# A change to a kernel

A Trainium2 kernel in Tile. Each change is traced through the code before it is run; then its result is given, and at the end why.

## The inputs

From the reference program:

~~~python
kernel_name = 'mk_decoder_preln_d1_seqx_r4_682b52'
~~~

The reference program's inputs, by name, type and shape:

~~~text
x: float32 [8, 512, 256]
ctx_1024: float32 [8, 64, 256]
mask_BxSxS2_if1: int32 [8, 512, 64]
L0_attn_w_qkv: float32 [768, 256]
L0_attn_w_out: float32 [256, 256]
L0_xattn_Wq: float32 [256, 256]
L0_xattn_bq: float32 [256]
L0_xattn_Wk: float32 [256, 256]
L0_xattn_bk: float32 [256]
L0_xattn_Wv: float32 [256, 256]
L0_xattn_bv: float32 [256]
L0_xattn_Wo: float32 [256, 256]
L0_xattn_bo: float32 [256]
L0_ffn_Wqkv: float32 [768, 256]
L0_ffn_bqkv: float32 [768]
L0_ffn_Wo: float32 [256, 256]
L0_ffn_bo: float32 [256]
L0_ffn_g1: float32 [256]
L0_ffn_be1: float32 [256]
L0_ffn_g2: float32 [256]
L0_ffn_be2: float32 [256]
L0_ffn_Wg: float32 [8, 256]
L0_ffn_W1: float32 [8, 256, 1024]
L0_ffn_b1: float32 [8, 1024]
L0_ffn_W2: float32 [8, 1024, 256]
L0_ffn_b2: float32 [8, 256]
~~~

## The kernel

This version passes the check below.

~~~python
from contextlib import ExitStack, contextmanager
import concourse.bass as bass
import concourse.tile as tile
from concourse import mybir
from concourse._compat import with_exitstack
F32 = mybir.dt.float32
I32 = mybir.dt.int32
BF16 = mybir.dt.bfloat16
AF = mybir.ActivationFunctionType
ALU = mybir.AluOpType
AX = mybir.AxisListType
PSUM = bass.MemoryType.PSUM
B, S, D = 8, 512, 256
P = 128
NC = S // P
H, HD = 16, 16
NKC = 64
PRE = 16
FH, FHD = 4, 64
E, DF = 8, 1024
NFC = DF // P
GP = P // B
NG = 4
NBLK = S // (GP * NG)
EPS = 1e-5
NEG = -1e30
NGRP = S // GP
NT = (B * S + E * (P - 1)) // P
ROW = 2 * D + 1
FAR = 1 << 20
C_ID, C_CUR, C_TRI, C_BM, C_FM, C_REP, C_REV, C_MISC = (0, 128, 256, 512, 768, 896, 1024, 1032)
C_LT, C_TOK, C_POS, C_TILE, C_128, C_SCAN, C_E4 = (1036, 1164, 1196, 1236, 1276, 1308, 1372)
C_H32, C_OF32, C_SELX, C_QUAD = (1380, 1636, 1892, 2148)
C_N = 2152
@contextmanager
def in_order(tc):
    traced = tc.nc.cur_bb.bb.instructions
    before = len(traced)
    yield
    et = mybir.EngineType
    last = {et.PE: None, et.DVE: None, et.Activation: None, et.Pool: None}
    for i in list(traced)[before:]:
        if i.engine in last:
            if last[i.engine] is not None:
                tc.add_manual_dep(
                    i,
                    last[i.engine].name,
                    mybir.DependencyInfo(mybir.DependencyClass.NoSync, mybir.DependencyReason.DATA),
                    reason="in_order",
                )
            last[i.engine] = i
def in_steps(works):
    step = 0
    works = sorted(works, key=lambda w: w[0])
    active = []
    while works or active:
        while works and works[0][0] <= step:
            active.insert(0, works.pop(0)[1])
        for w in list(active):
            if next(w, StopIteration) is StopIteration:
                active.remove(w)
        step += 1
@with_exitstack
def decoder_kernel(ctx: ExitStack, tc: tile.TileContext, a: dict, out: bass.AP):
    nc = tc.nc
    dram = ctx.enter_context(tc.tile_pool(name="dram", bufs=1, space=bass.MemoryType.DRAM))
    const = ctx.enter_context(tc.tile_pool(name="const", bufs=1))
    small = ctx.enter_context(tc.tile_pool(name="small", bufs=4))
    x2d = dram.tile([B, S, D], F32, name="x2d")
    rows_d = dram.tile([E * B * S, ROW], I32, name="rows_d")
    cst = const.tile([P, C_N], F32, name="cst")
    nc.sync.dma_start(cst, a["consts"])
    ident = cst[:, C_ID : C_ID + P]
    blk = cst[:, C_BM : C_BM + P]
    mask_e = cst[:, C_MISC : C_MISC + 1]
    mask_o = cst[:, C_MISC + 1 : C_MISC + 2]
    upto_q = const.tile([P, P], I32, name="upto_q")
    nc.vector.tensor_copy(upto_q, cst[:, C_TRI : C_TRI + P])
    upto_k = cst[:, C_TRI + P : C_TRI + 2 * P]
    nhalf = const.tile([P, NG], F32, name="nhalf")
    nc.gpsimd.memset(nhalf, -0.5)
    def row_bcast(pool, name):
        t = pool.tile([P, D], F32, name="bc_" + name)
        nc.sync.dma_start(t, a[name].partition_broadcast(P))
        return t
    def col(pool, ap, n, name):
        t = pool.tile([P, n], F32, name="col_" + name)
        nc.sync.dma_start(t, ap.rearrange("(c p) -> p c", p=P), allow_slow_non_contiguous=True)
        return t
    def weights(pool, name):
        n = a[name].shape[1]
        t = pool.tile([P, 2, n], F32, name="w_" + name)
        nc.sync.dma_start(t, a[name].rearrange("(k p) o -> p k o", p=P))
        return t
    def layernorm(dst, src):
        st = small.tile([P, NG, 6], F32, tag="st")
        mv = small.tile([P, NG, 2], F32, tag="mv")
        rs = small.tile([P, NG], F32, tag="rs")
        for i in range(NG):
            nc.vector.bn_stats(st[:, i, :], src[:, i, :])
        for i in range(NG):
            nc.vector.bn_aggr(mv[:, i, :], st[:, i, :])
        nc.vector.tensor_scalar(rs, mv[:, :, 1], EPS, None, ALU.add)
        nc.gpsimd.tensor_tensor(rs, rs, nhalf, ALU.pow)
        for i in range(NG):
            nc.vector.tensor_scalar(
                dst[:, i, :], src[:, i, :], mv[:, i, 0:1], rs[:, i : i + 1], ALU.subtract, ALU.mult
            )
    def transposed(dst, src, pool):
        for hf in range(2):
            ps = pool.tile([P, NG, P], F32, tag="m")
            for i in range(NG):
                nc.tensor.transpose(ps[:, i, :], src[:, i, hf * P : (hf + 1) * P], ident)
            if hf == 0:
                nc.vector.tensor_copy(dst[:, hf, :], ps.rearrange("p i t -> p (i t)"))
            else:
                nc.scalar.copy(dst[:, hf, :], ps.rearrange("p i t -> p (i t)"))
    def project(ps, w, o0, xT):
        for k in range(2):
            nc.tensor.matmul(ps, w[:, k, o0 : o0 + P], xT[:, k, :], start=k == 0, stop=k == 1)
    def project_rows(ps, w, o0, xT, t0):
        for k in range(2):
            nc.tensor.matmul(
                ps, xT[:, k, t0 : t0 + P], w[:, k, o0 : o0 + D], start=k == 0, stop=k == 1
            )
    with ExitStack() as p1:
        ps_a = p1.enter_context(tc.tile_pool(name="ps_a", bufs=2, space=PSUM))
        ps_m = p1.enter_context(tc.tile_pool(name="ps_m", bufs=4, space=PSUM))
        wp = p1.enter_context(tc.tile_pool(name="wp1", bufs=1))
        act = p1.enter_context(tc.tile_pool(name="act", bufs=2))
        one = p1.enter_context(tc.tile_pool(name="one", bufs=1))
        sp = p1.enter_context(tc.tile_pool(name="sp", bufs=4))
        ptp = p1.enter_context(tc.tile_pool(name="ptp", bufs=2))
        tmp = p1.enter_context(tc.tile_pool(name="tmp", bufs=4))
        wqkv = weights(wp, "wqkv")
        wout = weights(wp, "wout")
        xwk = weights(wp, "xwk")
        xwv = weights(wp, "xwv")
        xwq = weights(wp, "xwq")
        xwo = weights(wp, "xwo")
        xbk = col(wp, a["xbk"], 2, "xbk")
        xbq = col(wp, a["xbq"], 2, "xbq")
        xbv = row_bcast(wp, "xbv")
        xbo = row_bcast(wp, "xbo")
        ident_b = wp.tile([P, P], BF16, name="ident_b")
        nc.vector.tensor_copy(ident_b, ident)
        twice_b = wp.tile([NKC, 2, NKC], BF16, name="twice_b")
        nc.vector.tensor_copy(
            twice_b, cst[:NKC, C_ID : C_ID + NKC].unsqueeze(1).to_broadcast([NKC, 2, NKC])
        )
        selx_b = wp.tile([P, 2, P], BF16, name="selx_b")
        nc.vector.tensor_copy(
            selx_b, cst[:, C_SELX : C_SELX + 2 * P].rearrange("p (f k) -> p f k", f=2)
        )
        nxs = []
        for i in range(2):
            nxs.append(wp.tile([P, 2, 4, 32], BF16, name=f"nx{i}"))
            nc.gpsimd.memset(nxs[i], 0.0)
        heads32 = cst[:, C_H32 : C_H32 + 8 * 32].rearrange("p (j h) -> p j h", j=8)
        of32 = cst[:, C_OF32 : C_OF32 + 2 * P].rearrange("p (f d) -> p f d", f=2)
        kc = wp.tile([P, 2, B, 2, NKC], F32, name="kc")
        vc = wp.tile([P, B, H // 2, 2 * HD], F32, name="vc")
        nc.gpsimd.memset(vc, 0.0)
        ctxT = one.tile([P, 2, B * NKC], F32, tag="xT", name="ctxT")
        nc.sync.dma_start(ctxT, a["ctxT"].rearrange("(k p) t -> p k t", p=P))
        for hf in range(2):
            ps = ps_m.tile([P, 512], F32, tag="m")
            project(ps, xwk, hf * P, ctxT)
            for r, mask in enumerate((mask_e, mask_o)):
                nc.vector.tensor_scalar(
                    kc[:, hf, :, r, :],
                    ps.rearrange("p (b k) -> p b k", k=NKC),
                    xbk[:, hf : hf + 1],
                    mask,
                    ALU.add,
                    ALU.mult,
                )
        for b in range(B):
            ps = ps_m.tile([P, 512], F32, tag="m")
            for r in range(2):
                for k in range(2):
                    nc.tensor.matmul(
                        ps[r * 64 : (r + 1) * 64, :D],
                        ctxT[:, k, b * NKC : (b + 1) * NKC],
                        xwv[:, k, :],
                        start=k == 0,
                        stop=k == 1,
                    )
            for r in range(2):
                rows = slice(r * 64, (r + 1) * 64)
                nc.vector.tensor_tensor(
                    vc[rows, b, :, r * HD : (r + 1) * HD],
                    ps[rows, :D].rearrange("p (j d) -> p j d", d=2 * HD)[:, :, r * HD : (r + 1) * HD],
                    xbv[rows].rearrange("p (j d) -> p j d", d=2 * HD)[:, :, r * HD : (r + 1) * HD],
                    ALU.add,
                )
        vzs = []
        for i in range(2):
            vzs.append(wp.tile([P, NC, 2, D], F32, name=f"vz{i}"))
            nc.gpsimd.memset(vzs[i], 0.0)
        rows = [slice(32 * j, 32 * j + 32) for j in range(4)]
        state = [{} for _ in range(B)]
        def self_projections(b):
            t = state[b]
            t["x"] = xb = act.tile([P, NC, D], F32, tag="xb", bufs=3, name=f"xb{b}")
            nc.sync.dma_start(xb, a["x"][b].rearrange("(c p) d -> p c d", p=P))
            yield
            xn = one.tile([P, NC, D], F32, tag="xn", name=f"xn{b}")
            layernorm(xn, xb)
            yield
            xT = one.tile([P, 2, S], F32, tag="xT", name=f"xT{b}")
            transposed(xT, xn, ps_m)
            yield
            t["q"] = qT = act.tile([P, 2, S], F32, tag="qT", name=f"qT{b}")
            for hf in range(2):
                ps = ps_m.tile([P, 512], F32, tag="m")
                project(ps, wqkv, hf * P, xT)
                nc.scalar.activation(qT[:, hf, :], ps, AF.Copy, scale=0.25)
            yield
            t["k"] = kz = act.tile([P, 2, 2, S], F32, tag="kz", name=f"kz{b}")
            for hf in range(2):
                ps = ps_m.tile([P, 512], F32, tag="m")
                project(ps, wqkv, D + hf * P, xT)
                nc.vector.tensor_scalar(kz[:, hf, 0, :], ps, mask_e, None, ALU.mult)
                nc.scalar.activation(kz[:, hf, 1, :], ps, AF.Copy, scale=mask_o)
            yield
            t["v"] = vz = vzs[b % 2]
            def of_heads(t, r):
                return t.rearrange("p c (j r d) -> p c j r d", r=2, d=HD)[:, :, :, r, :]
            for c2 in range(NC // 2):
                ps = ps_m.tile([P, 2, D], F32, tag="m")
                for i in range(2):
                    project_rows(ps[:, i, :], wqkv, 2 * D, xT, (2 * c2 + i) * P)
                vc2 = vz[:, 2 * c2 : 2 * c2 + 2]
                nc.vector.tensor_copy(of_heads(vc2[:, :, 0, :], 0), of_heads(ps, 0))
                nc.scalar.copy(of_heads(vc2[:, :, 1, :], 1), of_heads(ps, 1))
            yield
            t["dv"] = dz = act.tile([P, NC - 1, 2, D], F32, tag="dz", name=f"dz{b}")
            for c in range(1, NC):
                nc.gpsimd.tensor_tensor(dz[:, c - 1], vz[:, c], vz[:, c - 1], ALU.subtract)
            t["kg"] = kg = act.tile([P, 2, P], F32, tag="kg", name=f"kg{b}")
            t["vg"] = vg = act.tile([P, 2, P], F32, tag="vg", name=f"vg{b}")
            ps = ps_m.tile([P, 2, P], F32, tag="m")
            for hf in range(2):
                for r in range(2):
                    nc.tensor.matmul(
                        ps[:, hf, :],
                        cst[:PRE, C_REP : C_REP + P],
                        vz[:PRE, 0, r, hf * P : (hf + 1) * P],
                        start=r == 0,
                        stop=r == 1,
                    )
                nc.vector.tensor_tensor(
                    kg[:, hf, :].rearrange("p (j r k) -> p j r k", r=2, k=PRE),
                    kz[:, hf, :, :PRE].unsqueeze(1).to_broadcast([P, 4, 2, PRE]),
                    blk.rearrange("p (j r k) -> p j r k", r=2, k=PRE),
                    ALU.mult,
                )
            nc.vector.tensor_tensor(
                vg, ps, blk.unsqueeze(1).to_broadcast([P, 2, P]), ALU.mult
            )
            t["o"] = act.tile([P, 2, S], F32, tag="oT", name=f"oT{b}")
        def add_output(b, w, oT):
            xb = state[b]["x"]
            for c2 in range(NC // 2):
                ps = ps_m.tile([P, 2, D], F32, tag="m")
                for i in range(2):
                    project_rows(ps[:, i, :], w, 0, oT, (2 * c2 + i) * P)
                sl = xb[:, 2 * c2 : 2 * c2 + 2, :]
                nc.vector.tensor_tensor(sl, ps, sl, ALU.add)
        def self_output(b):
            add_output(b, wout, state[b]["o"])
            yield
        def self_heads(b, c, hf):
            t = state[b]
            qT, kz, vz, dz, kg, vg, oT = (t[k] for k in ("q", "k", "v", "dv", "kg", "vg", "o"))
            q0 = c * P
            nk = P if c == 0 else P + PRE
            s = sp.tile([P, 8, P + PRE], F32, tag="s")
            nw = 1 if c == 0 else 2
            ps = []
            for jj in range(2):
                tl = ps_a.tile([P, 2, 512], F32, tag="a", name=f"sc{jj}")
                ps.append(tl[:, :, : 2 * nw * P].rearrange("p j (r w k) -> p j r w k", r=2, w=nw))
            for j in range(4):
                nc.tensor.matmul(
                    ps[j // 2][:, j % 2].rearrange("p r w k -> p r (w k)"),
                    qT[rows[j], hf, q0 : q0 + P],
                    kz[rows[j], hf, :, q0 + P - nw * P : q0 + P],
                    start=True,
                    stop=True,
                )
            if c > 0:
                pq = ps_m.tile([P, 8, PRE], F32, tag="m", name="pq")
                nc.tensor.matmul(
                    pq.rearrange("p h k -> p (h k)"),
                    qT[:, hf, q0 : q0 + P],
                    kg[:, hf, :],
                    start=True,
                    stop=True,
                )
            for jj in range(2):
                s4 = s[:, 4 * jj : 4 * jj + 4, :P].rearrange("p (j r) k -> p j r k", r=2)
                if c == 0:
                    nc.vector.tensor_tensor(
                        s4,
                        ps[jj][:, :, :, 0, :],
                        cst[:, C_CUR : C_CUR + P].unsqueeze(1).unsqueeze(1).to_broadcast([P, 2, 2, P]),
                        ALU.add,
                    )
                else:
                    nc.scalar.copy(s4, ps[jj][:, :, :, 0, :])
                    nc.vector.copy_predicated(
                        s4,
                        upto_q.unsqueeze(1).unsqueeze(1).to_broadcast([P, 2, 2, P]),
                        ps[jj][:, :, :, 1, :],
                    )
            if c > 0:
                nc.scalar.copy(s[:, :, P:], pq)
            if c == 1:
                nc.gpsimd.tensor_tensor(
                    s[:PRE, :, :PRE],
                    s[:PRE, :, :PRE],
                    cst[:PRE, C_CUR : C_CUR + PRE].unsqueeze(1).to_broadcast([PRE, 8, PRE]),
                    ALU.add,
                )
            nm = tmp.tile([P, 8], F32, tag="nm")
            nc.vector.tensor_reduce(nm, s[:, :, :nk], AX.X, ALU.max, negate=True)
            yield
            sm = tmp.tile([P, 8], F32, tag="sm")
            for h in range(8):
                nc.scalar.activation(
                    s[:, h, :nk],
                    s[:, h, :nk],
                    AF.Exp,
                    bias=nm[:, h : h + 1],
                    accum_out=sm[:, h : h + 1],
                )
            yield
            if c:
                sg = tmp.tile([P, 8, PRE], F32, tag="sg")
                nc.gpsimd.tensor_copy(sg, s[:, :, P:])
            rc = tmp.tile([P, 8], F32, tag="rc")
            nc.vector.reciprocal(rc, sm)
            pT = ptp.tile([P, 8, P], F32, tag="pT")
            pc = ptp.tile([P, 8, P], F32, tag="pc", name="pc") if c else pT
            for jj in range(2):
                hs = slice(4 * jj, 4 * jj + 4)
                pt = ps_m.tile([P, 4, P], F32, tag="m", name="pt")
                for h in range(4):
                    nc.tensor.transpose(pt[:, h, :], s[:, 4 * jj + h, :P], ident)
                if jj == 0:
                    nc.vector.tensor_copy(pT[:, hs, :], pt)
                else:
                    nc.scalar.copy(pT[:, hs, :], pt)
                if c:
                    nc.gpsimd.tensor_tensor(
                        pc[:, hs, :],
                        pT[:, hs, :],
                        upto_k.unsqueeze(1).to_broadcast([P, 4, P]),
                        ALU.mult,
                    )
            rx = tmp.tile([P, 8, HD], F32, tag="rx")
            nc.gpsimd.tensor_copy(rx, rc.unsqueeze(2).to_broadcast([P, 8, HD]))
            if c:
                pg = ps_m.tile([P, P], F32, tag="m", name="pg")
                nc.tensor.transpose(pg, sg.rearrange("p h k -> p (h k)"), ident)
                pgT = tmp.tile([P, P], F32, tag="pgT")
                nc.vector.tensor_copy(pgT, pg)
            yield
            ar = ps_m.tile([P, 2, P], F32, tag="m", name="ar")
            av = ar[:, 0, :]
            if c:
                nc.tensor.matmul(av, vg[:, hf, :], pgT, start=True, stop=False, skip_group_check=True)
            terms = [(vz[:, c], pT)] if c == 0 else [(vz[:, c - 1], pT), (dz[:, c - 1], pc)]
            for i, (v, p) in enumerate(terms):
                for r in range(2):
                    for j in range(4):
                        cols = hf * P + 32 * j
                        nc.tensor.matmul(
                            av[rows[j], :],
                            v[:, r, cols : cols + 32],
                            p[:, 2 * j + r, :],
                            start=c == 0 and r == 0,
                            stop=i == len(terms) - 1 and r == 1,
                            skip_group_check=True,
                        )
            nc.tensor.matmul(
                ar[:, 1, :], rx.rearrange("p h d -> p (h d)"), ident, start=True, stop=True,
                skip_group_check=True,
            )
            rT = tmp.tile([P, P], F32, tag="rT")
            nc.scalar.copy(rT, ar[:, 1, :])
            yield
            nc.vector.tensor_tensor(oT[:, hf, q0 : q0 + P], av, rT, ALU.mult)
        def context_start(b):
            t = state[b]
            xb = t["x"]
            xn = one.tile([P, NC, D], F32, tag="xn", name=f"yn{b}")
            layernorm(xn, xb)
            yield
            xT = one.tile([P, 2, S], F32, tag="xT", name=f"yT{b}")
            transposed(xT, xn, ps_m)
            mi = one.tile([P, NC, NKC], I32, tag="mi", name=f"mi{b}")
            nc.sync.dma_start(mi, a["mask"][b].rearrange("(c p) k -> p c k", p=P))
            t["mq"] = mq = one.tile([P, NC, NKC], BF16, tag="mq", name=f"mq{b}")
            nc.gpsimd.tensor_scalar(mq, mi, 0.0, NEG, ALU.is_equal, ALU.mult)
            yield
            t["xq"] = qT = one.tile([P, 2, S], F32, tag="xqT", name=f"xqT{b}")
            for hf in range(2):
                ps = ps_m.tile([P, 512], F32, tag="m")
                project(ps, xwq, hf * P, xT)
                nc.vector.tensor_scalar(
                    qT[:, hf, :], ps, xbq[:, hf : hf + 1], 0.25, ALU.add, ALU.mult
                )
            t["mT"] = one.tile([P, S], BF16, tag="mT", name=f"mT{b}")
            mj = one.tile([NKC, S], I32, tag="mj", name=f"mj{b}")
            nc.sync.dma_start(mj, a["maskT"][b])
            t["mk"] = mk = one.tile([NKC, S], BF16, tag="mk", name=f"mk{b}")
            nc.gpsimd.tensor_scalar(mk, mj, 0.0, NEG, ALU.is_equal, ALU.mult)
            t["xp"] = {}
            yield
            nc.gpsimd.tensor_tensor(xb, xb, xbo.unsqueeze(1).to_broadcast([P, NC, D]), ALU.add)
        def context_maxima(b, cc):
            t = state[b]
            qT = t["xq"]
            ps = [ps_a.tile([P, 2, 2, 4, NKC], F32, tag="a", name=f"xq{jj}") for jj in range(2)]
            for i in range(2):
                for hf in range(2):
                    for j in range(4):
                        nc.tensor.matmul(
                            ps[j // 2][:, j % 2, i, 2 * hf : 2 * hf + 2, :],
                            qT[rows[j], hf, (2 * cc + i) * P : (2 * cc + i + 1) * P],
                            kc[rows[j], hf, b],
                            start=i == hf == 0,
                            stop=False,
                            skip_group_check=True,
                        )
            for j in range(4):
                for i in range(2):
                    nc.tensor.matmul(
                        ps[j // 2][:, j % 2, i],
                        ident_b,
                        t["mq"][:, 2 * cc + i, :].unsqueeze(1).to_broadcast([P, 4, NKC]),
                        start=False,
                        stop=i == 1,
                        skip_group_check=True,
                    )
            nm = tmp.tile([P, 4, 2, 4], F32, tag="xnm")
            for jj in range(2):
                nc.vector.tensor_reduce(
                    nm[:, 2 * jj : 2 * jj + 2], ps[jj], AX.X, ALU.max, negate=True
                )
            nx = nxs[cc]
            nmv = nm.rearrange("p j i x -> p i j x")
            nc.vector.tensor_copy(nx[:, :, :, 0:8:2], nmv)
            nc.vector.tensor_tensor(nx[:, :, :, 1:8:2], nmv, nx[:, :, :, 0:8:2], ALU.subtract)
            yield
            pm = ps_m.tile([P, 2, P], BF16, tag="m", name="pm")
            for i in range(2):
                nc.tensor.transpose(pm[:, i, :], nx[:, i].rearrange("p j x -> p (j x)"), ident_b)
            nc.scalar.copy(
                t["mT"][:, 2 * cc * P : 2 * (cc + 1) * P], pm.rearrange("p i q -> p (i q)")
            )
        def context_scores(b, hf):
            t = state[b]
            qT = t["xq"]
            ps = [ps_a.tile([P, 2, S], F32, tag="a", name=f"xk{jj}") for jj in range(2)]
            for j in range(4):
                nc.tensor.matmul(
                    ps[j // 2][:, j % 2],
                    kc[rows[j], hf, b].rearrange("p r k -> p (r k)"),
                    qT[rows[j], hf, :],
                    start=True,
                    stop=False,
                )
            for j in range(4):
                nc.tensor.matmul(
                    ps[j // 2][:, j % 2],
                    twice_b.rearrange("p r k -> p (r k)"),
                    t["mk"],
                    start=False,
                    stop=False,
                )
            for j in range(4):
                nc.tensor.matmul(
                    ps[j // 2][:, j % 2],
                    selx_b[rows[j], hf, :],
                    t["mT"][rows[j], :],
                    start=False,
                    stop=True,
                )
            for jj in range(2):
                p = ptp.tile([P, 2, S], F32, tag="xp", bufs=4, name="xp")
                nc.scalar.activation(p, ps[jj], AF.Exp)
                t["xp"][hf, jj] = p
            yield
        def context_end(b):
            t = state[b]
            oT = one.tile([P, 2, S], F32, tag="xoT", name=f"xoT{b}")
            den = ps_m.tile([P, P], F32, tag="m", name="den")
            for hf in range(2):
                av = ps_m.tile([P, S], F32, tag="m", name="xav")
                for j in range(4):
                    nc.tensor.matmul(
                        av[rows[j], :],
                        vc[:, b, 4 * hf + j, :],
                        t["xp"][hf, j // 2][:, j % 2, :],
                        start=True,
                        stop=True,
                        skip_group_check=True,
                    )
                nc.scalar.copy(oT[:, hf, :], av)
            for hf in range(2):
                for j in range(4):
                    for c in range(NC):
                        nc.tensor.matmul(
                            den[rows[c], :],
                            heads32[:, 4 * hf + j, :],
                            t["xp"][hf, j // 2][:, j % 2, c * P : (c + 1) * P],
                            start=hf == j == 0,
                            stop=hf == 1 and j == 3,
                            skip_group_check=True,
                        )
            rd = tmp.tile([P, P], F32, tag="rd", bufs=1)
            nc.vector.reciprocal(rd, den)
            rz = one.tile([P, NC, P], F32, tag="rz", name=f"rz{b}")
            nc.gpsimd.tensor_tensor(
                rz,
                rd.unsqueeze(1).to_broadcast([P, NC, P]),
                cst[:, C_QUAD : C_QUAD + NC].unsqueeze(2).to_broadcast([P, NC, P]),
                ALU.mult,
            )
            yield
            for hf in range(2):
                ps = ps_m.tile([P, S], F32, tag="m")
                nc.tensor.matmul(
                    ps, of32[:, hf, :], rz.rearrange("p c q -> p (c q)"), start=True, stop=True
                )
                nc.vector.tensor_tensor(oT[:, hf, :], ps, oT[:, hf, :], ALU.mult)
            yield
            add_output(b, xwo, oT)
            nc.sync.dma_start(x2d[b].rearrange("(c p) d -> p c d", p=P), t["x"])
        works = []
        for b in range(B):
            s0 = 12 * b + 8
            works.append((s0 - 8, self_projections(b)))
            for u, at in enumerate((0, 1, 2, 3, 4, 5, 6, 9)):
                works.append((s0 + at, self_heads(b, u // 2, u % 2)))
            works.append((s0 + 14, self_output(b)))
            works.append((s0 + 15, context_start(b)))
            works.append((s0 + 19, context_maxima(b, 0)))
            works.append((s0 + 20, context_maxima(b, 1)))
            works.append((s0 + 22, context_scores(b, 0)))
            works.append((s0 + 23, context_scores(b, 1)))
            works.append((s0 + 24, context_end(b)))
        with in_order(tc):
            in_steps(works)
    wp = ctx.enter_context(tc.tile_pool(name="wp2", bufs=1))
    g2, be2 = (row_bcast(wp, n) for n in ("g2", "be2"))
    w2 = wp.tile([P, E, NFC, D], F32, name="w2")
    ones = wp.tile([P, P], F32, name="ones")
    nc.gpsimd.memset(ones, 1.0)
    seen0 = wp.tile([P, E], F32, name="seen0")
    nc.gpsimd.memset(seen0, 0.0)
    def over_tiles(row):
        return row.unsqueeze(1).to_broadcast([P, NG, D])
    seens = [seen0]
    with ExitStack() as p2:
        ps_a = p2.enter_context(tc.tile_pool(name="ps_a2", bufs=2, space=PSUM))
        ps_m = p2.enter_context(tc.tile_pool(name="ps_m2", bufs=4, space=PSUM))
        wf = p2.enter_context(tc.tile_pool(name="wf", bufs=1))
        fx = p2.enter_context(tc.tile_pool(name="fx", bufs=2))
        fs = p2.enter_context(tc.tile_pool(name="fs", bufs=3))
        state = [{} for _ in range(NBLK)]
        def block_load(n):
            state[n]["x"] = x2 = fx.tile([P, NG, D], F32, tag="x2", bufs=3, name=f"x2_{n}")
            for g in range(NG):
                p0 = (n * NG + g) * GP
                nc.sync.dma_start(x2[:, g, :], x2d[:, p0 : p0 + GP, :])
        block_load(0)
        fwqkv = weights(wf, "fwqkv")
        fwo = weights(wf, "fwo")
        fbqkv = col(wf, a["fbqkv"][: 2 * D], 4, "fbqkv")
        fbv = wf.tile([P, D], F32, name="fbv")
        nc.sync.dma_start(fbv, a["fbqkv"][2 * D :].partition_broadcast(P))
        fbo = row_bcast(wf, "fbo")
        g1, be1 = (row_bcast(wf, n) for n in ("g1", "be1"))
        wg = weights(wf, "wg")
        fbq = wf.tile([P, 2], F32, name="fbq")
        nc.vector.tensor_scalar(fbq, fbqkv[:, :2], 0.125, None, ALU.mult)
        ident_b = wf.tile([P, P], BF16, name="fident_b")
        nc.vector.tensor_copy(ident_b, ident)
        fm_b = wf.tile([P, P], BF16, name="fm_b")
        nc.vector.tensor_copy(fm_b, cst[:, C_FM : C_FM + P])
        def norm(dst, src):
            st = small.tile([P, NG, 6], F32, tag="st")
            mv = small.tile([P, NG, 2], F32, tag="mv")
            rs = small.tile([P, NG], F32, tag="rs")
            for i in range(NG):
                nc.vector.bn_stats(st[:, i, :], src[:, i, :])
            for i in range(NG):
                nc.vector.bn_aggr(mv[:, i, :], st[:, i, :])
            nc.vector.tensor_scalar(rs, mv[:, :, 1], EPS, None, ALU.add)
            nc.gpsimd.tensor_tensor(rs, rs, nhalf, ALU.pow)
            yield
            for i in range(NG):
                nc.vector.tensor_scalar(
                    dst[:, i, :], src[:, i, :], mv[:, i, 0:1], rs[:, i : i + 1], ALU.subtract, ALU.mult
                )
        def block_start(n):
            t = state[n]
            x2 = t["x"]
            xn = fx.tile([P, NG, D], F32, tag="xn", bufs=1, name=f"fxn_{n}")
            yield from norm(xn, x2)
            if n + 2 < NBLK:
                block_load(n + 2)
            yield
            xT = fx.tile([P, 2, 512], F32, tag="xT", bufs=1, name=f"fxT_{n}")
            transposed(xT, xn, ps_m)
            t["yr"] = yr = fx.tile([P, NG, ROW], F32, tag="y", bufs=5, name=f"y_{n}")
            nc.gpsimd.tensor_tensor(yr[:, :, :D], xn, over_tiles(fbo), ALU.add)
            yield
            t["q"], t["k"], t["v"] = [], [], []
            for hf in range(2):
                ps = ps_m.tile([P, 512], F32, tag="m")
                project(ps, fwqkv, hf * P, xT)
                q = fx.tile([P, 512], F32, tag="q", bufs=4)
                nc.scalar.activation(q, ps, AF.Identity, bias=fbq[:, hf : hf + 1], scale=0.125)
                t["q"].append(q)
                ps = ps_m.tile([P, 512], F32, tag="m")
                project(ps, fwqkv, D + hf * P, xT)
                k = fx.tile([P, 512], F32, tag="k", bufs=4)
                nc.scalar.activation(k, ps, AF.Identity, bias=fbqkv[:, 2 + hf : 3 + hf])
                t["k"].append(k)
                yield
            for gg in range(NG // 2):
                ps = ps_m.tile([P, 2, D], F32, tag="m")
                for i in range(2):
                    project_rows(ps[:, i, :], fwqkv, 2 * D, xT, (2 * gg + i) * P)
                v = fx.tile([P, 2, D], F32, tag="v", bufs=4)
                nc.vector.tensor_tensor(v, ps, fbv.unsqueeze(1).to_broadcast([P, 2, D]), ALU.add)
                t["v"].append(v)
            nc.gpsimd.tensor_tensor(yr[:, :, D : 2 * D], x2, over_tiles(be2), ALU.add)
            nc.gpsimd.tensor_copy(
                yr[:, :, 2 * D], cst[:, C_TOK + n * NG : C_TOK + (n + 1) * NG]
            )
        def group(n, g):
            t = state[n]
            t0 = g * P
            ps = ps_a.tile([P, 2, 512], F32, tag="a")
            sc = ps.rearrange("p r (f k) -> p r f k", k=P)[:, :, :2]
            for r in range(2):
                nc.tensor.matmul(
                    sc[:, r],
                    ident_b,
                    fm_b.unsqueeze(1).to_broadcast([P, 2, P]),
                    start=True,
                    stop=False,
                    skip_group_check=True,
                )
            for hf in range(2):
                for r in range(2):
                    rows = slice(64 * r, 64 * r + 64)
                    nc.tensor.matmul(
                        sc[:, r, hf],
                        t["q"][hf][rows, t0 : t0 + P],
                        t["k"][hf][rows, t0 : t0 + P],
                        start=False,
                        stop=True,
                        skip_group_check=True,
                    )
            nm = small.tile([P, 2, 2], F32, tag="fnm")
            nc.vector.tensor_reduce(nm, sc, AX.X, ALU.max, negate=True)
            yield
            s = fs.tile([P, 2, 2, P], F32, tag="s")
            sm = small.tile([P, 2, 2], F32, tag="fsm")
            for r in range(2):
                for hf in range(2):
                    nc.scalar.activation(
                        s[:, r, hf],
                        sc[:, r, hf],
                        AF.Exp,
                        bias=nm[:, r, hf : hf + 1],
                        accum_out=sm[:, r, hf : hf + 1],
                    )
            yield
            nc.vector.reciprocal(sm, sm)
            nc.gpsimd.tensor_tensor(s, s, sm.unsqueeze(3).to_broadcast([P, 2, 2, P]), ALU.mult)
            yield
            pt = ps_m.tile([P, FH, P], F32, tag="m")
            for r in range(2):
                for hf in range(2):
                    nc.tensor.transpose(pt[:, 2 * r + hf, :], s[:, r, hf, :], ident)
            pT = fs.tile([P, FH, P], F32, tag="pT")
            nc.scalar.copy(pT, pt)
            yield
            av = ps_m.tile([P, 2, P], F32, tag="m")
            for hf in range(2):
                for r in range(2):
                    nc.tensor.matmul(
                        av[64 * r : 64 * r + 64, hf, :],
                        t["v"][g // 2][:, g % 2, (2 * hf + r) * FHD : (2 * hf + r + 1) * FHD],
                        pT[:, 2 * r + hf, :],
                        start=True,
                        stop=True,
                    )
            oT = fs.tile([P, 2, P], F32, tag="oT")
            nc.scalar.copy(oT, av)
            yield
            ps = ps_m.tile([P, D], F32, tag="m")
            project_rows(ps, fwo, 0, oT, 0)
            y = t["yr"][:, g, :D]
            nc.vector.tensor_tensor(y, ps, y, ALU.add)
        def block_end(n):
            yr = state[n]["yr"]
            y = yr[:, :, :D]
            yield from norm(y, y)
            nc.gpsimd.tensor_tensor(y, y, over_tiles(g1), ALU.mult)
            yield
            nc.gpsimd.tensor_tensor(y, y, over_tiles(be1), ALU.add)
            yield
            yT = fx.tile([P, 2, 512], F32, tag="yT", bufs=1, name=f"fyT_{n}")
            transposed(yT, y, ps_m)
            yield
            ps = ps_m.tile([P, NG, E], F32, tag="m")
            for g in range(NG):
                for k in range(2):
                    nc.tensor.matmul(
                        ps[:, g, :], yT[:, k, g * P : (g + 1) * P], wg[:, k, :], start=k == 0, stop=k == 1
                    )
            lg = small.tile([P, NG, E], F32, tag="lg")
            nc.vector.tensor_copy(lg, ps)
            top = small.tile([P, NG], F32, tag="top")
            mk = small.tile([P, NG, E], F32, tag="emk")
            for i in range(2):
                nc.vector.tensor_reduce(top, lg, AX.X, ALU.max)
                nc.vector.tensor_tensor(
                    mk, lg, top.unsqueeze(2).to_broadcast([P, NG, E]), ALU.is_equal
                )
                if i == 0:
                    rev = cst[:, C_REV : C_REV + E].unsqueeze(1).to_broadcast([P, NG, E])
                    nc.vector.tensor_tensor(lg, mk, rev, ALU.mult)
            before = []
            for g in range(NG):
                before.append(seens[-1])
                nseen = small.tile([P, E], F32, tag="seen", bufs=10, name=f"seen{n}_{g}")
                nc.vector.tensor_tensor(nseen, seens[-1], mk[:, g, :], ALU.add)
                seens.append(nseen)
            yield
            pr = ps_m.tile([P, NG, E], F32, tag="m")
            for g in range(NG):
                nc.tensor.matmul(
                    pr[:, g, :], cst[:, C_LT : C_LT + P], mk[:, g, :], start=True, stop=False
                )
                nc.tensor.matmul(pr[:, g, :], ones, before[g], start=False, stop=True)
            rk = small.tile([P, NG, E], F32, tag="rk")
            nc.vector.tensor_tensor(
                rk, pr, cst[:, C_E4 : C_E4 + E].unsqueeze(1).to_broadcast([P, NG, E]), ALU.add
            )
            nc.vector.tensor_tensor(rk, rk, mk, ALU.mult)
            slot = small.tile([P, NG], F32, tag="slot")
            nc.vector.tensor_reduce(slot, rk, AX.X, ALU.add)
            sloti = small.tile([P, NG], I32, tag="sloti")
            nc.vector.tensor_copy(sloti, slot)
            for g in range(NG):
                nc.gpsimd.indirect_dma_start(
                    out=rows_d,
                    out_offset=bass.IndirectOffsetOnAxis(ap=sloti[:, g : g + 1], axis=0),
                    in_=yr[:, g, :].bitcast(I32),
                    in_offset=None,
                )
        def expert_weights():
            for e in range(E):
                nc.sync.dma_start(w2[:, e], a["W2"][e].rearrange("(c p) d -> p c d", p=P))
                yield
        block_load(1)
        works = [(9, expert_weights())]
        for n in range(NBLK):
            works.append((4 * n, block_start(n)))
            for g in range(NG):
                works.append((4 * n + 6 + g, group(n, g)))
            works.append((4 * n + 15, block_end(n)))
        with in_order(tc):
            in_steps(works)
    seen = seens[-1]
    ps_f = ctx.enter_context(tc.tile_pool(name="ps_f", bufs=4, space=PSUM))
    ps_m = ctx.enter_context(tc.tile_pool(name="ps_m3", bufs=4, space=PSUM))
    ws = ctx.enter_context(tc.tile_pool(name="ws", bufs=3))
    mo = ctx.enter_context(tc.tile_pool(name="mo", bufs=2))
    tb = []
    for i in range(3):
        tb.append(wp.tile([P, ROW], F32, name=f"tb{i}"))
        nc.gpsimd.memset(tb[i], 0.0)
    pn = ps_m.tile([P, E], F32, tag="m")
    nc.tensor.matmul(pn, ones, seen, start=True, stop=True)
    cnt = wp.tile([P, E], F32, name="cnt")
    nc.vector.tensor_copy(cnt, pn)
    def by_pairs(n, m, name):
        return wp.tile([P, n, m], F32, name=name)
    t8 = by_pairs(E, NGRP, "t8")
    nc.vector.tensor_tensor(
        t8,
        cnt.unsqueeze(2).to_broadcast([P, E, NGRP]),
        cst[:, C_128 : C_128 + NGRP].unsqueeze(1).to_broadcast([P, E, NGRP]),
        ALU.is_gt,
    )
    nt = wp.tile([P, E], F32, name="nt")
    nc.vector.tensor_reduce(nt, t8, AX.X, ALU.add)
    sc = by_pairs(E, E, "sc")
    nc.vector.tensor_tensor(
        sc,
        nt.unsqueeze(1).to_broadcast([P, E, E]),
        cst[:, C_SCAN : C_SCAN + E * E].rearrange("p (a b) -> p a b", b=E),
        ALU.mult,
    )
    first = wp.tile([P, E], F32, name="first")
    nc.vector.tensor_reduce(first, sc, AX.X, ALU.add)
    last = wp.tile([P, E], F32, name="last")
    nc.vector.tensor_tensor(last, first, nt, ALU.add)
    tiles = cst[:, C_TILE : C_TILE + NT].unsqueeze(2).to_broadcast([P, NT, E])
    own = by_pairs(NT, E, "own")
    nc.vector.tensor_tensor(own, tiles, first.unsqueeze(1).to_broadcast([P, NT, E]), ALU.is_ge)
    past = by_pairs(NT, E, "past")
    nc.vector.tensor_tensor(past, tiles, last.unsqueeze(1).to_broadcast([P, NT, E]), ALU.is_ge)
    ei = wp.tile([P, NT], F32, name="ei")
    nc.vector.tensor_reduce(ei, past, AX.X, ALU.add)
    nc.vector.tensor_scalar(ei, ei, float(E - 1), None, ALU.min)
    eidx = wp.tile([P, NT], I32, name="eidx")
    nc.vector.tensor_copy(eidx, ei)
    nc.vector.tensor_tensor(own, own, past, ALU.subtract)
    off = wp.tile([P, E], F32, name="off")
    nc.vector.scalar_tensor_tensor(
        off, first, -float(P), cst[:, C_E4 : C_E4 + E], ALU.mult, ALU.add
    )
    end = wp.tile([P, E], F32, name="end")
    nc.vector.scalar_tensor_tensor(end, first, float(P), cnt, ALU.mult, ALU.add)
    pos = cst[:, C_POS : C_POS + NT]
    tmp8 = by_pairs(NT, E, "tmp8")
    nc.vector.tensor_tensor(tmp8, own, end.unsqueeze(1).to_broadcast([P, NT, E]), ALU.mult)
    void = wp.tile([P, NT], F32, name="void")
    nc.vector.tensor_reduce(void, tmp8, AX.X, ALU.add)
    nc.vector.tensor_tensor(void, pos, void, ALU.is_ge)
    nc.vector.tensor_scalar(void, void, float(FAR), None, ALU.mult)
    nc.vector.tensor_tensor(tmp8, own, off.unsqueeze(1).to_broadcast([P, NT, E]), ALU.mult)
    src = wp.tile([P, NT], F32, name="src")
    nc.vector.tensor_reduce(src, tmp8, AX.X, ALU.add)
    nc.vector.tensor_tensor(src, src, pos, ALU.add)
    nc.vector.tensor_tensor(src, src, void, ALU.add)
    srci = wp.tile([P, NT], I32, name="srci")
    nc.vector.tensor_copy(srci, src)
    for i in range(NT):
        e_sp = nc.sync.value_load(eidx[0:1, i : i + 1], min_val=0, max_val=E - 1)
        e_pe = nc.tensor.value_load(eidx[0:1, i : i + 1], min_val=0, max_val=E - 1)
        w1 = ws.tile([P, 2, DF], F32, tag="w1", name=f"w1_{i}")
        nc.sync.dma_start(w1, a["W1"][bass.ds(e_sp, 1)].rearrange("o (k p) f -> p (o k) f", p=P))
        b1 = ws.tile([P, NFC], F32, tag="b1", name=f"b1_{i}")
        nc.sync.dma_start(b1, a["b1"][bass.ds(e_sp, 1)].rearrange("o p c -> p (o c)"))
        b2 = ws.tile([P, D], F32, tag="b2", name=f"b2_{i}")
        nc.sync.dma_start(
            b2, a["b2"][bass.ds(e_sp, 1)].to_broadcast([P, D])
        )
        t = tb[i % len(tb)]
        nc.gpsimd.indirect_dma_start(
            out=t.bitcast(I32),
            out_offset=None,
            in_=rows_d,
            in_offset=bass.IndirectOffsetOnAxis(ap=srci[:, i : i + 1], axis=0),
            bounds_check=E * B * S - 1,
            oob_is_err=False,
        )
        to = small.tile([P, 1], I32, tag="to")
        nc.vector.tensor_tensor(to, t[:, 2 * D : 2 * D + 1], void[:, i : i + 1], ALU.add)
        pt = ps_m.tile([P, 2, P], F32, tag="m")
        for k in range(2):
            nc.tensor.transpose(pt[:, k, :], t[:, k * P : (k + 1) * P], ident)
        tT = mo.tile([P, 2, P], F32, tag="tT")
        nc.vector.tensor_copy(tT, pt)
        h = mo.tile([P, NFC, P], F32, tag="h")
        for f4 in range(2):
            ps = ps_f.tile([P, 4, P], F32, tag="a")
            for j in range(4):
                f = f4 * 4 + j
                for k in range(2):
                    nc.tensor.matmul(
                        ps[:, j, :], w1[:, k, f * P : (f + 1) * P], tT[:, k, :], start=k == 0, stop=k == 1
                    )
            for j in range(4):
                f = f4 * 4 + j
                if f4 == 0:
                    nc.scalar.activation(h[:, f, :], ps[:, j, :], AF.Relu, bias=b1[:, f : f + 1])
                else:
                    nc.vector.tensor_scalar(h[:, f, :], ps[:, j, :], b1[:, f : f + 1], 0.0, ALU.add, ALU.max)
        ps = ps_m.tile([P, D], F32, tag="m")
        for f in range(NFC):
            nc.tensor.matmul(
                ps, h[:, f, :], w2[:, bass.ds(e_pe, 1), f, :].rearrange("p o d -> p (o d)"), start=f == 0, stop=f == NFC - 1
            )
        r = mo.tile([P, D], F32, tag="r")
        nc.gpsimd.tensor_tensor(r, t[:, :D], b2, ALU.add)
        nc.vector.tensor_tensor(r, ps, r, ALU.add)
        st = small.tile([P, 6], F32, tag="st1")
        mv = small.tile([P, 2], F32, tag="mv1")
        nc.vector.bn_stats(st, r)
        nc.vector.bn_aggr(mv, st)
        rs = small.tile([P, 1], F32, tag="rs1")
        nc.vector.tensor_scalar(rs, mv[:, 1:2], EPS, None, ALU.add)
        nc.gpsimd.tensor_tensor(rs, rs, nhalf[:, :1], ALU.pow)
        nc.vector.tensor_scalar(r, r, mv[:, 0:1], rs, ALU.subtract, ALU.mult)
        nc.gpsimd.tensor_tensor(r, r, g2, ALU.mult)
        nc.vector.tensor_tensor(r, r, t[:, D : 2 * D], ALU.add)
        nc.gpsimd.indirect_dma_start(
            out=out.rearrange("b s d -> (b s) d"),
            out_offset=bass.IndirectOffsetOnAxis(ap=to, axis=0),
            in_=r,
            in_offset=None,
            bounds_check=B * S - 1,
            oob_is_err=False,
        )
def _constants():
    import numpy as np
    i = np.arange(P)
    c = np.zeros((P, C_N), np.float32)
    c[:, C_ID : C_ID + P] = np.eye(P)
    far = np.float32(NEG)
    cur = np.where(i[None, :] <= i[:, None], 0, far)
    c[:, C_CUR : C_CUR + P] = cur
    upto = i[None, :] <= i[:, None]
    c[:, C_TRI : C_TRI + P] = upto
    c[:, C_TRI + P : C_TRI + 2 * P] = upto.T
    c[:, C_BM : C_BM + P] = i[:, None] // HD == i[None, :] // HD
    c[:, C_FM : C_FM + P] = np.where(i[:, None] % GP == i[None, :] % GP, 0, far)
    c[:PRE, C_REP : C_REP + P] = i[:PRE, None] == i[None, :] % PRE
    c[:, C_REV : C_REV + E] = np.arange(E, 0, -1)
    c[:, C_LT : C_LT + P] = i[:, None] < i[None, :]
    c[:, C_TOK : C_TOK + NGRP] = (i // GP * S + i % GP)[:, None] + GP * np.arange(NGRP)
    c[:, C_POS : C_POS + NT] = i[:, None] + P * np.arange(NT)
    c[:, C_TILE : C_TILE + NT] = np.arange(NT)
    c[:, C_128 : C_128 + NGRP] = P * np.arange(NGRP)
    c[:, C_SCAN : C_SCAN + E * E] = (np.arange(E)[None, :] < np.arange(E)[:, None]).reshape(-1)
    c[:, C_E4 : C_E4 + E] = B * S * np.arange(E)
    h32 = np.arange(32) % H
    for j in range(H // 2):
        c[:, C_H32 + 32 * j : C_H32 + 32 * (j + 1)] = h32[None, :] == 2 * j + i[:, None] // NKC
    for hf in range(2):
        c[:, C_OF32 + hf * P : C_OF32 + (hf + 1) * P] = i[:, None] % 32 == hf * 8 + i[None, :] // HD
    for hf in range(2):
        c[:, C_SELX + hf * P : C_SELX + (hf + 1) * P] = (
            i[:, None] % 32 // 2 == 2 * hf + i[None, :] // NKC
        )
    c[:, C_QUAD : C_QUAD + NC] = i[:, None] // 32 == np.arange(NC)
    c[:, C_MISC] = i // HD % 2 == 0
    c[:, C_MISC + 1] = i // HD % 2 == 1
    return c
def build(nc, arrays):
    args = {
        name: nc.dram_tensor(f"in_{name}", v.shape, mybir.dt.from_np(v.dtype), kind="ExternalInput").ap()
        for name, v in arrays.items()
    }
    out = nc.dram_tensor("out_0", (B, S, D), F32, kind="ExternalOutput").ap()
    with tile.TileContext(nc) as tc:
        decoder_kernel(tc, args, out)
def layout(i):
    import numpy as np
    def t(name):
        return np.ascontiguousarray(np.asarray(i[name]).T)
    def v(name):
        return np.ascontiguousarray(np.asarray(i[name]))
    return {
        "consts": _constants(),
        "x": v("x"),
        "mask": v("mask_BxSxS2_if1"),
        "maskT": np.ascontiguousarray(v("mask_BxSxS2_if1").transpose(0, 2, 1)),
        "ctxT": np.ascontiguousarray(v("ctx_1024").reshape(B * NKC, D).T),
        "wqkv": t("L0_attn_w_qkv"),
        "wout": t("L0_attn_w_out"),
        "xwq": t("L0_xattn_Wq"),
        "xbq": v("L0_xattn_bq"),
        "xwk": t("L0_xattn_Wk"),
        "xbk": v("L0_xattn_bk"),
        "xwv": t("L0_xattn_Wv"),
        "xbv": v("L0_xattn_bv"),
        "xwo": t("L0_xattn_Wo"),
        "xbo": v("L0_xattn_bo"),
        "fwqkv": t("L0_ffn_Wqkv"),
        "fbqkv": v("L0_ffn_bqkv"),
        "fwo": t("L0_ffn_Wo"),
        "fbo": v("L0_ffn_bo"),
        "g1": v("L0_ffn_g1"),
        "be1": v("L0_ffn_be1"),
        "g2": v("L0_ffn_g2"),
        "be2": v("L0_ffn_be2"),
        "wg": t("L0_ffn_Wg"),
        "W1": v("L0_ffn_W1"),
        "b1": np.ascontiguousarray(v("L0_ffn_b1").reshape(E, NFC, P).transpose(0, 2, 1)),
        "W2": v("L0_ffn_W2"),
        "b2": v("L0_ffn_b2"),
    }
def kernel(**inputs):
    import concourse.bacc as bacc
    from concourse.bass_utils import run_bass_kernel_spmd
    arrays = layout(inputs)
    nc = bacc.Bacc("TRN2", target_bir_lowering=False, num_devices=1)
    build(nc, arrays)
    r = run_bass_kernel_spmd(nc, [{f"in_{k}": v for k, v in arrays.items()}], core_ids=[0])
    return r.results[0]["out_0"]
~~~

## The check

Each version is built for the chip and then run in the instruction-level simulator with its race detector on. The run must end, and the outputs must be finite and agree with the reference within bounds. A version can fail by a data race, a semaphore race, a deadlock, NaN or inf, wrong values, a read of memory that it has not written, or a refusal by the build. The simulator fills memory that was never written with NaN and refuses most reads of bytes that still belong to an earlier tile. Tile gives a tile its slot at its first write; tiles of one tag take their slots in the order in which the code first writes them, while other ready work may be reordered; a deadlock over slots is found when the kernel is built. The race detector takes semaphore waits and drains, with what follows from them, as order. Queue order serves between TensorE's matmuls and transposes, except in the row-tile case below; on another engine it does not order a compute instruction's write after an earlier compute instruction's read, whatever the distance. It also counts as data races, when nothing orders them, two engines on one PSUM bank and 32-partition quadrant, reads included; two matmuls from different row tiles of one tiling mode into one bank and quadrant; and two Pool instructions in which different Q7 cores both read or both write the same 16 partitions, the cores being counted from each operand's start partition. A wait on an engine's compute instruction covers its earlier compute instructions. Most reads of SBUF or PSUM bytes last written under another tensor's name are refused, padding included.

## Change 1, to the kernel above

~~~diff
--- before.py
+++ after.py
@@ -593,7 +593,7 @@
         nc.vector.tensor_copy(ident_b, ident)
         fm_b = wf.tile([P, P], BF16, name="fm_b")
         nc.vector.tensor_copy(fm_b, cst[:, C_FM : C_FM + P])
-        def norm(dst, src):
+        def norm(dst, src, g=None, be=None):
             st = small.tile([P, NG, 6], F32, tag="st")
             mv = small.tile([P, NG, 2], F32, tag="mv")
             rs = small.tile([P, NG], F32, tag="rs")
@@ -605,9 +605,18 @@
             nc.gpsimd.tensor_tensor(rs, rs, nhalf, ALU.pow)
             yield
             for i in range(NG):
-                nc.vector.tensor_scalar(
-                    dst[:, i, :], src[:, i, :], mv[:, i, 0:1], rs[:, i : i + 1], ALU.subtract, ALU.mult
-                )
+                m, r = mv[:, i, 0:1], rs[:, i : i + 1]
+                if g is None:
+                    nc.vector.tensor_scalar(
+                        dst[:, i, :], src[:, i, :], m, r, ALU.subtract, ALU.mult
+                    )
+                else:
+                    nc.vector.scalar_tensor_tensor(
+                        dst[:, i, :], src[:, i, :], m, g, ALU.subtract, ALU.mult
+                    )
+                    nc.vector.scalar_tensor_tensor(
+                        dst[:, i, :], dst[:, i, :], r, be, ALU.mult, ALU.add
+                    )
         def block_start(n):
             t = state[n]
             x2 = t["x"]
@@ -633,6 +642,8 @@
                 k = fx.tile([P, 512], F32, tag="k", bufs=4)
                 nc.scalar.activation(k, ps, AF.Identity, bias=fbqkv[:, 2 + hf : 3 + hf])
                 t["k"].append(k)
+                if hf == 0:
+                    nc.gpsimd.tensor_tensor(yr[:, :, D : 2 * D], x2, over_tiles(be2), ALU.add)
                 yield
             for gg in range(NG // 2):
                 ps = ps_m.tile([P, 2, D], F32, tag="m")
@@ -641,7 +652,6 @@
                 v = fx.tile([P, 2, D], F32, tag="v", bufs=4)
                 nc.vector.tensor_tensor(v, ps, fbv.unsqueeze(1).to_broadcast([P, 2, D]), ALU.add)
                 t["v"].append(v)
-            nc.gpsimd.tensor_tensor(yr[:, :, D : 2 * D], x2, over_tiles(be2), ALU.add)
             nc.gpsimd.tensor_copy(
                 yr[:, :, 2 * D], cst[:, C_TOK + n * NG : C_TOK + (n + 1) * NG]
             )
@@ -715,10 +725,7 @@
         def block_end(n):
             yr = state[n]["yr"]
             y = yr[:, :, :D]
-            yield from norm(y, y)
-            nc.gpsimd.tensor_tensor(y, y, over_tiles(g1), ALU.mult)
-            yield
-            nc.gpsimd.tensor_tensor(y, y, over_tiles(be1), ALU.add)
+            yield from norm(y, y, g1, be1)
             yield
             yT = fx.tile([P, 2, 512], F32, tag="yT", bufs=1, name=f"fyT_{n}")
             transposed(yT, y, ps_m)
@@ -770,6 +777,7 @@
                     in_=yr[:, g, :].bitcast(I32),
                     in_offset=None,
                 )
+                yield
         def expert_weights():
             for e in range(E):
                 nc.sync.dma_start(w2[:, e], a["W2"][e].rearrange("(c p) d -> p c d", p=P))
@@ -906,9 +914,8 @@
         rs = small.tile([P, 1], F32, tag="rs1")
         nc.vector.tensor_scalar(rs, mv[:, 1:2], EPS, None, ALU.add)
         nc.gpsimd.tensor_tensor(rs, rs, nhalf[:, :1], ALU.pow)
-        nc.vector.tensor_scalar(r, r, mv[:, 0:1], rs, ALU.subtract, ALU.mult)
-        nc.gpsimd.tensor_tensor(r, r, g2, ALU.mult)
-        nc.vector.tensor_tensor(r, r, t[:, D : 2 * D], ALU.add)
+        nc.vector.scalar_tensor_tensor(r, r, mv[:, 0:1], g2, ALU.subtract, ALU.mult)
+        nc.vector.scalar_tensor_tensor(r, r, rs, t[:, D : 2 * D], ALU.mult, ALU.add)
         nc.gpsimd.indirect_dma_start(
             out=out.rearrange("b s d -> (b s) d"),
             out_offset=bass.IndirectOffsetOnAxis(ap=to, axis=0),
~~~

### Trace

1. The hunks in order.
   - `norm` gains `g` and `be`. With them it issues two `scalar_tensor_tensor` per tile in place of one `tensor_scalar`; it touches `mv`, `rs` and `dst`.
   - In `block_start` the `be2` add into `yr[:, :, D : 2 * D]` moves from the last stage into the `hf == 0` pass.
   - `block_end` calls `norm(y, y, g1, be1)`. Two Pool instructions and one `yield` go.
   - A `yield` enters the scatter loop over `sloti[:, g : g + 1]` and `yr[:, g, :]`.
   - In the last loop the mult by `g2` on Pool and two Vector operations become two `scalar_tensor_tensor` on `r`, `g2`, `rs` and `t`.

2. `norm` first. Is the algebra kept? The first instruction gives (src - m) * g, the second multiplies by `r` and adds `be`. That is ((src - m) * r) * g + be up to rounding.
   Operands: `m` and `r` are [P, 1] fp32 in SBUF, `g1` and `be1` are [P, D] fp32 in SBUF, and every operand starts at partition 0. The Trainium skill's VectorE page warns of two SBUF inputs that start in different quadrants; here all start in quadrant 0. The output has the same addresses as the first input, element for element, so the in-place form holds.
   `g1` and `be1` are written by `row_bcast(wf, n)` before any block runs. `norm(xn, x2)` leaves `g` as None and takes the old branch. In the new branch the second instruction reads what the first wrote on the same engine; Tile tracks that dependency and emits the wait.

3. The moved `be2` add. Who has written `x2` and created `yr` by then? `yr` is made in the stage before `hf == 0`, and `x2` was read by `norm` two stages earlier. `be2` comes from `wp2`. The add now stands one or more stages earlier than before, so it ends its read of `x2` sooner. The region `D : 2 * D` is disjoint from the region `:D` that `group` updates. This place closes.

4. The stage counts of `block_end(n)`, which starts at step 4n + 15. Each `next` runs to the following `yield`.
   - 4n + 15: statistics and `pow`, up to the `yield` in `norm`.
   - 4n + 16: the normalisation, then `yield`.
   - 4n + 17: `yT` and `transposed`, then `yield`.
   - 4n + 18: gating and the `seen` tiles, then `yield`.
   - 4n + 19: ranks, `sloti`, the scatter for g = 0, then the new `yield`.
   - 4n + 20: g = 1. 4n + 21: g = 2. 4n + 22: g = 3.
   In the earlier code the extra `yield` after the mult put ranks at 4n + 20, with all four scatters in that step. The last read of `yr` therefore moves from 4n + 20 to 4n + 22.

5. Question: does the longer life of `yr` fit `tag="y", bufs=5`? NBLK = 512 / (16 * 4) = 8, so blocks 5, 6 and 7 reuse slots.
   `block_start(n)` starts at 4n. Step 4n runs to the `yield` in `norm`; 4n + 1 runs to the `yield` after `block_load(n + 2)`; 4n + 2 makes `yr` and writes it first with
   `nc.gpsimd.tensor_tensor(yr[:, :, :D], xn, over_tiles(fbo), ALU.add)`.
   For block n + 5 that is step 4(n + 5) + 2 = 4n + 22, the same step as the scatter g = 3 of block n.
   For n = 0: `y_0` is first written at step 2, `y_1` at 6, `y_2` at 10, `y_3` at 14, `y_4` at 18 and `y_5` at 22. All five slots are held at 22 unless `y_0` is finished.

6. Which of the two is written first within step 22? `in_steps` does `active.insert(0, works.pop(0)[1])` and walks `list(active)` from the front, so later starters run first. `block_start(5)` was inserted at step 20, `block_end(0)` at step 15. `block_start(5)` therefore stands ahead, and its Pool add to `y_5` is traced before the scatter of `yr[:, 3, :]` of block 0.

7. Is that order binding, or may the scheduler move the scatter ahead? All of this runs under `with in_order(tc)`, which gives each instruction on PE, DVE, Activation and Pool a NoSync dependency on the previous one of that engine. `nc.gpsimd.indirect_dma_start` is issued from Pool, and so is the add. The scatter g = 3 of block 0 is thus held behind the add to `y_5`.
   The add to `y_5` needs a slot of tag `y`. The oldest is `y_0`, whose release depends on all its accessors, the scatter g = 3 among them. The cycle is: add to `y_5`, release of `y_0`, scatter g = 3 of block 0, add to `y_5`.
   Could another tile free a slot? `y_1` has its `block_end` from step 19 and its last scatter at 26; `y_2` to `y_4` end later still. Their scatters also follow the add on Pool, so no slot comes free.

8. Check against the earlier spacing: there, the last scatter of block 0 was traced at step 20, two steps before the add to `y_5`, so the release could come first. The single scatter at step 22 breaks this; those for g = 0, 1 and 2 at 19, 20 and 21 still precede it. Removing the `g1`/`be1` stage gained one step, while the new yields cost three.

9. Other tags under the longer life. `sloti` has four slots and one tile per block: block 4 writes at 16 + 19 = 35, long after 22. The first three `seen` tiles of block 0 are last read at step 19 and the fourth at step 23, and block 1 makes its own at 22, within ten slots. Neither adds a cycle.

10. The tail. `r` minus mean times `g2`, then times `rs` plus `t[:, D : 2 * D]`, equals the earlier result. `rs` comes from Pool and is read by Vector, for which Tile sets a wait. `t` is `tb[i % 3]`, and its last reader is still a Vector instruction ahead of the final scatter. Operands are fp32 in SBUF at partition 0, so this closes.

11. Weighing: the arithmetic, operand rules and moved add hold. The scatter loop's `yield` puts the last read of `y_0` behind the first write of `y_5` on Pool's fixed order, with only five slots. That cycle depends on no timing, and a deadlock over slots is found at the build. The forecast is a deadlock, met before any simulation.

Verdict before the run: it deadlocks (chance of passing: 4 in 100).

### Result

The version deadlocked.

~~~text
DeadlockException: Deadlock detected!
Tile y_5_8168 (needed by I-8169, InstTensorTensor from kernel.py::631) is waiting for a slot of tag 'y' of pool 'fx' (bufs=5); all of that tag's slots are held by y_0_7175, y_1_7258, y_2_7405, y_3_7618, y_4_7869.
If the tiles on a line above must be live at the same time, raise bufs= for their tag or give some of them another tag.
  line 1011, in kernel: build(nc, arrays)
  line 968, in build: with tile.TileContext(nc) as tc:
~~~

## Trying a fix

Steps 5 to 7 found this fault: the message's `y_5`, needed by I-8169 at line 631, waits for a `y` slot held by `y_0`, whose g = 3 scatter follows it on Pool. A repair must trace that scatter first; swapping one `yield` does so without a sixth buffer.

~~~diff
--- before.py
+++ after.py
@@ -628,7 +628,7 @@
             xT = fx.tile([P, 2, 512], F32, tag="xT", bufs=1, name=f"fxT_{n}")
             transposed(xT, xn, ps_m)
+            yield
             t["yr"] = yr = fx.tile([P, NG, ROW], F32, tag="y", bufs=5, name=f"y_{n}")
             nc.gpsimd.tensor_tensor(yr[:, :, :D], xn, over_tiles(fbo), ALU.add)
-            yield
             t["q"], t["k"], t["v"] = [], [], []
             for hf in range(2):
~~~

The first write of block n + 5's `y` moves to step 4n + 23, after block n's last scatter at 4n + 22, so five slots suffice and no space is added. `xn` has one buffer and now lives until 4n + 3, but its next write is at 4n + 5. The first use of `yr` by `group` is at 4n + 11. What remains is rounding in the new normalisation, which could flip a close expert choice; that risk is small. Chance of passing: 88 in 100.

The patched version passed the check.

The run confirms that moving the `yield` ahead of the first write of `yr` clears the deadlock; no run was made on a chip. The patch cures the fault and keeps one scatter per step. It gives up the early `fbo` add, now one step later, so `xn` stays in use for one step more. Another place to mend is the new `yield` in the scatter loop, limited to the first two scatters. The sentence that a repair must trace that scatter first holds only for five slots and under Pool's fixed order. With a sixth slot, if SBUF has room for it, `y_5` would not wait for `y_0`, and the slot of `y_0` would be wanted only by `y_6` at step 26, after the scatter at 22. No run tested the other hunks alone.

## Why change 1 failed

Tile gives a tile its slot at its first write, and a slot comes free after the last use of the tile that holds it. Under `in_order`, a last use that Pool issues must therefore be traced before the Pool write that takes the slot over. In the passing kernel all four scatters of block 0 stood at step 20, two steps before the first write of `y_5`.

On a chip. The build stops while the instructions are being ordered, so no program exists and nothing reaches a chip.

The trace in hindsight. Steps 4 to 7 decided it: last read of `yr` at 4n + 22, first write of `y_5` at step 22, newer work first, then the Pool chain. The recount holds: 20 before the change, less one for the removed stage, plus three for the new yields, gives 22. The patched version keeps the new `norm`, the moved `be2` add and the rewritten tail, so its pass in the simulator agrees with steps 2, 3 and 10.

To carry over. When a yield is added to or removed from an interleaved generator whose instructions are chained in traced order, recompute the step of a tile's last read and of the first write that reuses its slot. If both are issued by one engine of such a chain, the write falls in an earlier step than the read and no other slot of the tag can come free, the build deadlocks. If they fall in the same step, check which piece of work is run first.
